# A change to a kernel

A Trainium2 kernel in raw Bass for eight cores. Each change is traced through the code before it is run; then its result is given, and at the end why.

## The inputs

The reference program's inputs, by name, type and shape, before any split over the cores:

~~~text
x: float32 [4, 256, 256]
ctx_1024: float32 [4, 256, 128]
fside_BxSx2_0: float32 [4, 256, 2]
L0_xattn_Wq: float32 [128, 128]
L0_xattn_bq: float32 [128]
L0_xattn_Wk: float32 [128, 128]
L0_xattn_bk: float32 [128]
L0_ffn_gate_weight: float32 [8, 256]
L0_ffn_gate_up_weights: float32 [8, 352, 256]
L0_ffn_down_weights: float32 [8, 256, 176]
L0_ffn_shared_gate_up: float32 [704, 256]
L0_ffn_shared_down: float32 [256, 352]
L1_xattn_Wq: float32 [256, 256]
L1_xattn_Wkv: float32 [128, 512]
L1_xattn_Wout: float32 [256, 256]
L1_xattn_bout: float32 [256]
L1_ffn_gate_w: float32 [256, 8]
L1_ffn_w1: float32 [8, 256, 128]
L1_ffn_b1: float32 [8, 128]
L1_ffn_w2: float32 [8, 128, 256]
L1_ffn_b2: float32 [8, 256]
L1_ffn_shared_w1: float32 [256, 256]
L1_ffn_shared_b1: float32 [256]
L1_ffn_shared_w2: float32 [256, 256]
L1_ffn_shared_b2: float32 [256]
~~~

## The kernel

This version passes the check below. Parts that the changes do not touch are left out, as marked.

~~~python
from contextlib import ExitStack
import concourse.bass as bass
from concourse import mybir
CORES = 8
P = 128
B, S, D = 4, 256, 256
C = 128
KT = S // P
DC = D // P
E = 8
R = E + 1
F0, FS0 = 176, 352
F1, FS1 = 128, 256
N0, N1 = E * F0 + FS0, E * F1 + FS1
NC0, NC1 = -(-N0 // P), N1 // P
SLAB = 3 * P
SLABS = [(lo, min(SLAB, N0 - lo)) for lo in range(0, N0, SLAB)]
H, HD = 32, 8
HALF = HD // 2
SLOT = 32
# ... lines 21 to 27 stand in the diff
ROUND = 12582912.0
PI_BELOW = 3.1415925
GUESS = float(0x5f3759df + (1 << 30) - (1 << 22))
LOWEST, LOWER = -3.0e38, -3.3e38
F32, F16, I32 = mybir.dt.float32, mybir.dt.float16, mybir.dt.int32
ALU = mybir.AluOpType
ACT = mybir.ActivationFunctionType
X = mybir.AxisListType.X
def columns(*parts):
    at, to = {}, 0
# ... lines 38 to 42 left out
TOK, TOK_W = columns(("x", D), ("ident", P), ("pos", 3 * HD), ("freq", 3 * HD), ("phase", 3 * HD),
                     ("gate0", DC * E), ("gate1", DC * E))
ATT, ATT_W = columns(("wkv", 2 * D), ("wq", DC * D), ("wout", DC * D), ("b1T", NC1))
# ... lines 46 to 50 left out
def xattn_moe_kernel(nc, ctx_in, tok_in, att_in, hid0_in, down0_in, w1_in, w2_in, b2_in, bout_in, out):
    with ExitStack() as ctx:
        def sb(name, *shape, dt=F32):
            return ctx.enter_context(nc.sbuf_tensor(name, list(shape), dt))
        def sem(name):
            return ctx.enter_context(nc.semaphore(name))
        bank = ctx.enter_context(nc.psum_tensor("bank", [P, 8, 512], F32))
        ctx_s, tok_s, att_s = sb("ctx_s", P, CTX_W), sb("tok_s", P, TOK_W), sb("att_s", P, ATT_W)
        ctxT, wqT, wkT, bq, bk = (ctx_s[:, CTX[n]] for n in ("ctxT", "wqT", "wkT", "bq", "bk"))
        x, ident, pos, freq, phase = (tok_s[:, TOK[n]] for n in ("x", "ident", "pos", "freq", "phase"))
        gate_w = [tok_s[:, TOK[n]].rearrange("p (k e) -> p k e", k=DC) for n in ("gate0", "gate1")]
        wkv, b1T = att_s[:, ATT["wkv"]], att_s[:, ATT["b1T"]]
        wq, wout = (att_s[:, ATT[n]].rearrange("p (k d) -> p k d", k=DC) for n in ("wq", "wout"))
        hid0_s = sb("hid0_s", P, 2 * DC * N0)
        hid0_h, hid0_l = (sb(n, P, 2 * DC * N0, dt=F16) for n in ("hid0_h", "hid0_l"))
        down0_s = sb("down0_s", P, NC0, D)
        w1_h, w1_l = (sb(n, P, DC, N1, dt=F16) for n in ("w1_h", "w1_l"))
# ... lines 68 to 74 stand in the diff
        norms = "abqc"
        stats, mv, nhalf, newton, rstd, xn, xnT = ({s: sb(f"{n}_{s}", P, w) for s in norms} for n, w in
                                    (("stats", 6), ("mv", 2), ("nhalf", 1), ("newton", 1), ("rstd", 1), ("xn", D), ("xnT", D)))
        xnT_h, xnT_l = ({s: sb(f"{n}_{s}", P, D, dt=F16) for s in "bc"} for n in ("xnT_h", "xnT_l"))
        start, factor = sb("start", P, 1), {s: sb(f"factor_{s}", P, 1) for s in "bc"}
        half_factor, factor2 = sb("half_factor", P, 1), sb("factor2", P, 1)
        guess = {s: sb(f"guess_{s}", P, 1, dt=I32) for s in norms}
        lg, top8, top2, rest, picked, gate_f, comb = ([sb(f"{n}{i}", P, w) for i in range(2)] for n, w in
# ... lines 83 to 88 stand in the diff
        nmax0, sum0, rec0 = sb("nmax0", P, KT), sb("sum0", P, KT), sb("rec0", P, KT)
        att, attT = sb("att", P, KT, S), sb("attT", P, KT, S)
        half, both, act0 = (sb(n, P, 2, SLAB) for n in ("half", "both", "act0"))
        act0T = sb("act0T", P, NC0, P)
        ang, turns, trig = (sb(n, P, 3 * HD) for n in ("ang", "turns", "trig"))
        k_s = sb("k_s", P, KT, D)
# ... lines 95 to 100 left out
        WRING = 4
        weights_of, results_of = WRING * 2 * KT * P, G * P
        late_h, late_l = hid0_h[:].bitcast(F32), hid0_l[:].bitcast(F32)
        wT = late_h[:, 0:weights_of].rearrange("p (i j t q) -> p i j t q", i=WRING, j=2, t=KT)
        oT = late_h[:, weights_of:weights_of + results_of].rearrange("p (g q) -> p g q", q=P)
        orec = sb("orec", P, H)
        attn, attnT, y = (late_l[:, 2 * NC1 * P + i * D:2 * NC1 * P + (i + 1) * D] for i in range(3))
# ... lines 108 to 115 stand in the diff
        slab_loaded = [sem(f"slab_loaded{i}") for i in range(len(SLABS))]
        down0_loaded, w1_loaded, w2_loaded, b2_loaded, bout_loaded = (
            sem(n) for n in ("down0_loaded", "w1_loaded", "w2_loaded", "b2_loaded", "bout_loaded"))
        out_stored = sem("out_stored")
        slots_set, ident16_ready, stir_set = sem("slots_set"), sem("ident16_ready"), sem("stir_set")
        dve_step, pool_step = sem("dve_step"), sem("pool_step")
        xn_ready, xnT_psum, xnT_ready = ({s: sem(f"{n}_{s}") for s in norms}
                                         for n in ("xn_ready", "xnT_psum", "xnT_ready"))
        xnT_high, xnT_low = ({s: sem(f"{n}_{s}") for s in "bc"} for n in ("xnT_high", "xnT_low"))
        hid0_high, hid0_low = ([sem(f"{n}{i}") for i in range(len(SLABS))] for n in ("hid0_high", "hid0_low"))
        w_high, w1_low, w2_low, zero_set = sem("w_high"), sem("w1_low"), sem("w2_low"), sem("zero_set")
# ... lines 127 to 133 stand in the diff
        attT_ready = [sem(f"attT_ready{k}") for k in range(KT)]
        hid0_psum, half_ready, act0_ready, act0T_psum, act0T_ready, y0_psum, xb_ready = (
            sem(n) for n in ("hid0_psum", "half_ready", "act0_ready", "act0T_psum", "act0T_ready", "y0_psum",
                             "xb_ready"))
        ang_ready, trig_ready = sem("ang_ready"), sem("trig_ready")
        k_psum, v_psum, k_ready, v_ready, ka_ready, kaT_psum, kaT_ready = (
            sem(n) for n in ("k_psum", "v_psum", "k_ready", "v_ready", "ka_ready", "kaT_psum", "kaT_ready"))
        kz_ready = [sem(f"kz_ready{k}") for k in range(3)]
        q1_psum, rstd_q_ready, q_ready, qT1_psum, qT1_ready, nat_psum, nmax_ready = (
            sem(n) for n in ("q1_psum", "rstd_q_ready", "q_ready", "qT1_psum", "qT1_ready", "nat_psum", "nmax_ready"))
        qa_ready = [sem(f"qa_ready{k}") for k in range(3)]
        qmT_psum, qmT_ready, lgT_psum, w_ready = (sem(n) for n in ("qmT_psum", "qmT_ready", "lgT_psum", "w_ready"))
        o_psum, oback_psum, attn_ready = (sem(n) for n in ("o_psum", "oback_psum", "attn_ready"))
# ... lines 147 to 155 stand in the diff
        XM = bank[:, 1, 0:D]
        XNT = {s: [bank[:, k, 0:P] for k in ks] for s, ks in (("a", (4, 7)), ("b", (7, 3)), ("q", (2, 0)), ("c", (5, 7)))}
        GATE = [bank[:, 7, 0:E], bank[:, 4, 0:E]]
# ... lines 159 to 165 stand in the diff
            (range(0, G // 4), 6, 7), (range(G // 4, G // 2), 4, 5), (range(G // 2, G), 1, 6))]
        Q_HEADS = [slice(HG * groups[0], HG * (groups[-1] + 1)) for groups, *_ in QUERIES]
        QM_T = bank[:, 7].bitcast(F16)[:, 0:P]
# ... lines 169 to 175 stand in the diff
            return bank[:, 2 * (s % 2) + 1, 0:SLABS[s][1]]
        def act0T_place(s):
            return bank[:, 4 + s % 2, 0:SLAB].rearrange("p (c t) -> p c t", t=P)
        def natural_place(g):
# ... lines 180 to 193 stand in the diff
            nc.tensor.matmul(to, ah, bh, start=first, stop=False)
            nc.tensor.matmul(to, ah, bl, start=False, stop=False)
            return nc.tensor.matmul(to, al, bh, start=False, stop=last)
        def rotate(engine, link, n, src, factor, angles, heads, dst, high_also, ready):
            cols, pairs = slice(heads.start * HD, heads.stop * HD), 2 * (heads.stop - heads.start)
            co, si, to = (a[:, n, cols] for a in (turn_cos, turn_sin, turned))
# ... lines 200 to 207 left out
            cp, sp, tp = (a.rearrange("p (h i a) -> p h i a", i=2, a=HALF) for a in (co, si, to))
# ... lines 209 to 215 left out
            engine.tensor_tensor(parts[:, :, 3 - high_also], whole, parts[:, :, 0], ALU.subtract).then_inc(ready, 1)
        LOW_BY_DVE = ((3, 1), (4, 1))
        PIECES0 = [(s, k) for s in range(len(SLABS)) for k in range(DC)]
        def piece0(s, k):
            lo, n = SLABS[s]
# ... lines 221 to 223 left out
        def _(sp):
            sp.dma_start(ctx_s[:], ctx_in).then_inc(ctx_loaded, 16)
            sp.dma_start(tok_s[:], tok_in).then_inc(tok_loaded, 16)
            sp.dma_start(att_s[:], att_in).then_inc(att_loaded, 16)
            for i, (lo, n) in enumerate(SLABS):
                part = slice(2 * DC * lo, 2 * DC * (lo + n))
                sp.dma_start(hid0_s[:, part], hid0_in[:, part]).then_inc(slab_loaded[i], 16)
            full = N0 // P
            sp.dma_start(down0_s[:, 0:full], down0_in[0:full * P].rearrange("(k p) n -> p k n", p=P)).then_inc(down0_loaded, 16)
            sp.dma_start(down0_s[0:hid0(full), full], down0_in[full * P:N0]).then_inc(down0_loaded, 16)
            sp.dma_start(bout_s[:], bout_in.partition_broadcast(P)).then_inc(bout_loaded, 16)
            sp.dma_start(w1_s[:], w1_in.rearrange("(k p) n -> p k n", p=P)).then_inc(w1_loaded, 16)
            sp.dma_start(w2_s[:], w2_in.rearrange("(k p) n -> p k n", p=P)).then_inc(w2_loaded, 16)
            sp.dma_start(b2_s[:], b2_in).then_inc(b2_loaded, 16)
            sp.wait_ge(slots_set, 2)
            for part, (groups, _) in enumerate(KEYS):
                sp.wait_ge(kaT_ready, part + 1)
                gs = slice(groups[0], groups[-1] + 1)
# ... lines 242 to 248 stand in the diff
        def _(pool):
            g = nc.gpsimd
            steps = [0]
            def link(ins):
                steps[0] += 1
# ... lines 254 to 265 stand in the diff
            g.memset(va[:, :, :, HD + 1:SLOT], 0.0)
            g.memset(va[:, :, :, HD:HD + 1], 1.0).then_inc(slots_set, 1)
            g.memset(kz[:].rearrange("p j g s -> p (j g s)").bitcast(F32), 0.0).then_inc(slots_set, 1)
            for s, k in PIECES0:
                if (s, k) not in LOW_BY_DVE:
                    part = piece0(s, k)
                    pool.wait_ge(hid0_high[s], k + 1)
                    g.tensor_tensor(hid0_l[:, part], hid0_s[:, part], hid0_h[:, part], ALU.subtract).then_inc(hid0_low[s], 1)
# ... lines 274 to 280 left out
            def high_part(n):
                loaded, _, src, high, _ = splits[n]
                pool.wait_ge(loaded, 16)
                g.tensor_tensor(high, src, zero[:].to_broadcast(list(src.shape)), ALU.add).then_inc(w_high, 1)
            def low_part(n):
                _, low, src, high, rest_of = splits[n]
                pool.wait_ge(w_high, n + 1)
                g.tensor_tensor(rest_of, src, high, ALU.subtract).then_inc(low, 1)
            pool.wait_ge(zero_set, 1)
            high_part(0)
            pool.wait_ge(q_ready, 1)
            rotate(g, link, 0, q_s, None, trig[:, 0:HD], Q_HEADS[2], qa, 1, qa_ready[2])
            pool.wait_ge(bout_loaded, 16)
            pool.wait_ge(xb_ready, 1)
            g.tensor_tensor(xb_bout[:], xb[:], bout_s[:], ALU.add).then_inc(base_ready, 1)
            low_part(0)
# ... lines 297 to 303 stand in the diff
        def _(pe):
            mm, tr = nc.tensor.matmul, nc.tensor.transpose
            def stirred(k, times):
                for _ in range(times):
                    mm(bank[:, k, 0:512], stir[:, 0:P], stir[:], start=True, stop=True)
            def turn(s):
# ... lines 310 to 320 stand in the diff
            mm(Q0, wqT, ctxT, start=True, stop=True).then_inc(qk0_psum, 1)
            mm(K0, wkT, ctxT, start=True, stop=True).then_inc(qk0_psum, 1)
            stirred(1, 6)
            pe.wait_ge(q0_ready, 1)
            pe.wait_ge(k0_ready, 1)
            for t in range(KT):
                mm(ENERGY[t], qT0[:, t * P:(t + 1) * P], kT0[:], start=True, stop=True).then_inc(energy_psum, 1)
# ... lines 328 to 333 left out
            pe.wait_ge(xnT_ready["a"], DC)
# ... lines 335 to 343 left out
            def context_values(t):
                mm(V1[:, t], ctxT[:, t * P:(t + 1) * P], wkv[:, D:2 * D], start=True, stop=True).then_inc(v_psum, 1)
            def hidden0(s):
# ... lines 347 to 350 left out
                for w, place in enumerate((gate0_place(s), up0_place(s))):
                    for kind, (rows, weights, weights_ready, rows_ready) in enumerate(kinds):
                        for c in range(DC):
                            if w == 0 and weights_ready is not None:
                                pe.wait_ge(weights_ready, DC)
                            if s == 0 and w == 0 and rows_ready is not None:
                                pe.wait_ge(rows_ready, c + 1)
                            part = weights[:, piece0(s, c)].rearrange("p (w n) -> p w n", w=2)[:, w]
                            last = mm(place, rows["b"][:, c * P:(c + 1) * P], part, start=(kind == 0 and c == 0),
# ... lines 360 to 366 stand in the diff
                if s == 1:
                    pe.wait_ge(k_ready, 1)
                if s >= 2:
                    pe.wait_ge(act0T_ready, s - 1)
                for c in range(-(-n // P)):
                    m = min(P, n - c * P)
                    last = tr(act0T_place(s)[0:m, c], act0[:, s % 2, c * P:c * P + m], ident)
                last.then_inc(act0T_psum, 1)
            def down0(s):
                lo, n = SLABS[s]
# ... lines 377 to 385 left out
            def keys_turn(part):
                groups, place = KEYS[part]
                if part == 0:
                    pe.wait_ge(ka_ready, KT)
                    pe.wait_ge(ident16_ready, 1)
                    pe.wait_ge(comb_ready[0], 1)
# ... lines 392 to 466 left out
            def values(i):
                g, k = i // 2, i % 2
                piece = [n for n, (groups, *_) in enumerate(PIECES) if g in groups][0]
# ... lines 470 to 482 left out
            def back(piece, some):
                groups, _, place = PIECES[piece]
                pe.wait_ge(oT_ready[piece], 1)
# ... lines 486 to 492 left out
            def attn_turn(k):
                pe.wait_ge(attn_ready, (1, len(PIECES))[k])
                tr(ATTN_T[k], attn[:, k * P:(k + 1) * P], ident).then_inc(attnT_psum, 1)
# ... lines 496 to 527 left out
            back(2, PIECES[2][0])
            project(0)
            attn_turn(1)
            project(1)
            def hidden1(n):
                if n == 0:
# ... lines 534 to 541 stand in the diff
                    for k in range(DC):
                        cols, rows = slice(c * P, (c + 1) * P), slice(k * P, (k + 1) * P)
                        last = products(hid1_place(n)[:, i * P:(i + 1) * P], (w1_h[:, k, cols], w1_l[:, k, cols]),
# ... lines 545 to 597 stand in the diff
            def split0(s, k):
                if k == 0:
                    sc.wait_ge(slab_loaded[s], 16)
                copy(hid0_h[:, piece0(s, k)], hid0_s[:, piece0(s, k)]).then_inc(hid0_high[s], 1)
            def turn(s, chunks):
                for c in chunks:
                    sc.wait_ge(xnT_psum[s], c + 1)
                    copy(xnT[s][:, c * P:(c + 1) * P], XNT[s][c]).then_inc(xnT_ready[s], 1)
            sc.wait_ge(slots_set, 1)
            act(spare[:, 1:2], spare[:, 0:1], ACT.Sin)
            sc.wait_ge(tok_loaded, 16)
            copy(ident16[:], ident).then_inc(ident16_ready, 1)
            sc.wait_ge(qk0_psum, 2)
            act(kT0[:], K0, ACT.Identity, bias=bk).then_inc(k0_ready, 1)
            sc.wait_ge(ang_ready, 1)
            act(trig[:], ang[:], ACT.Sin).then_inc(trig_ready, 1)
            act(spare[:, 2:3], spare[:, 0:1], ACT.Exp)
            for t in range(KT):
                sc.wait_ge(nmax0_ready, t + 1)
                act(att[:, t], ENERGY[t], ACT.Exp, bias=nmax0[:, t:t + 1], accum_out=sum0[:, t:t + 1]).then_inc(att_exp, 1)
            turn("a", range(DC))
            split0(0, 0)
            sc.wait_ge(attT_psum, 1)
            copy(attT[:, 0], ATT_T[0]).then_inc(attT_ready[0], 1)
# ... lines 622 to 625 left out
            sc.wait_ge(k_psum, 1)
            copy(k_s[:].rearrange("p t d -> p (t d)"), K1.rearrange("p t d -> p (t d)")).then_inc(k_ready, 1)
            turn_parts("b")
            def take_context_values():
                sc.wait_ge(slots_set, 1)
                sc.wait_ge(v_psum, KT)
# ... lines 632 to 634 left out
            def half0(s):
                sc.wait_ge(hid0_psum, 2 * s + 1)
                if s == 0:
                    sc.wait_ge(half_factor_ready, 1)
                if s >= 2:
                    sc.wait_ge(act0_ready, s - 1)
                act(half[:, s % 2, 0:SLABS[s][1]], gate0_place(s), ACT.Tanh, scale=half_factor[:, 0:1]).then_inc(half_ready, 1)
            def take0(s):
                lo, n = SLABS[s]
                sc.wait_ge(act0T_psum, s + 1)
# ... lines 645 to 649 left out
            def take_keys(part):
                groups, place = KEYS[part]
                sc.wait_ge(kaT_psum, part + 1)
                copy(kaT[:, groups[0]:groups[-1] + 1].rearrange("p g s -> p (g s)"), place).then_inc(kaT_ready, 1)
            split0(2, 1)
            half0(0)
            sc.wait_ge(ntop_ready[0], 1)
            act(gate_f[0][:], lg[0][:], ACT.Exp, bias=ntop[0][:], accum_out=gsum[0][:]).then_inc(gate_done[0], 1)
# ... lines 658 to 675 left out
            sc.wait_ge(rstd_q_ready, 1)
            sc.wait_ge(q1_psum, len(QUERIES))
            act(q_s, QUERIES[2][1], ACT.Identity, scale=rstd["q"][:, 0:1]).then_inc(q_ready, 1)
            def take_queries(k):
                groups, _, place = QUERIES[k]
                sc.wait_ge(qT1_psum, k + 1)
                copy(qT1[:, groups[0]:groups[-1] + 1].rearrange("p g q -> p (g q)"), place).then_inc(qT1_ready, 1)
            def take_max_turn(g):
                sc.wait_ge(qmT_psum, g + 1)
                copy(qmT[:, g], QM_T).then_inc(qmT_ready, 1)
            def weights(i):
                sc.wait_ge(lgT_psum, i + 1)
                if i >= WRING:
                    sc.wait_ge(o_psum, i - WRING + 1)
                act(wT[:, i % WRING].rearrange("p j t q -> p (j t q)"), logits_place(i).rearrange("p j t q -> p (j t q)"),
                    ACT.Exp, scale=SCALE).then_inc(w_ready, 1)
# ... lines 692 to 698 left out
                    take_max_turn(g + 1)
                weights(2 * g + 1)
            groups, place, _ = PIECES[-1]
            sc.wait_ge(o_psum, 2 * G)
            copy(oT[:, groups[0]:groups[-1] + 1].rearrange("p g q -> p (g q)"), place).then_inc(oT_ready[-1], 1)
            for k in range(DC):
# ... lines 705 to 727 stand in the diff
            steps = [0]
            def link(ins):
                steps[0] += 1
                ins.then_inc(dve_step, 1)
                dve.wait_ge(dve_step, steps[0])
            def settle():
                v.memset(spare_v[:], 0.0)
            def moments(s, src):
                link(v.bn_stats(stats[s][:], src))
                settle()
                link(v.bn_aggr(mv[s][:], stats[s][:]))
            def half_variance(s):
                link(v.tensor_scalar(nhalf[s][:], mv[s][:, 1:2], EPS, -0.5, ALU.add, ALU.mult))
            def lessened(s, by):
                link(v.tensor_scalar(nhalf[s][:], nhalf[s][:], by[:, 0:1], by[:, 0:1], ALU.mult, ALU.mult))
            def guess_root(s, to):
                link(v.tensor_scalar(guess[s][:], nhalf[s][:].bitcast(I32), 1, None, ALU.logical_shift_right))
                link(v.tensor_scalar(to[:].bitcast(I32), guess[s][:], -1.0, GUESS, ALU.mult, ALU.add))
            def newton_step(s, to):
                link(v.tensor_scalar(newton[s][:], to[:], to[:, 0:1], nhalf[s][:, 0:1], ALU.mult, ALU.mult))
                link(v.scalar_tensor_tensor(to[:], newton[s][:], 1.5, to[:], ALU.add, ALU.mult))
            def centred(s, src):
                v.tensor_scalar(xn[s][:], src, mv[s][:, 0:1], None, ALU.subtract).then_inc(xn_ready[s], 1)
            def scaled(s, src, by):
                v.tensor_scalar(xn[s][:], src, mv[s][:, 0:1], by[:, 0:1], ALU.subtract, ALU.mult).then_inc(xn_ready[s], 1)
            def turn_low(s):
                for c in range(DC):
                    dve.wait_ge(xnT_high[s], c + 1)
                    cols = slice(c * P, (c + 1) * P)
                    v.tensor_tensor(xnT_l[s][:, cols], XNT[s][c], xnT_h[s][:, cols], ALU.subtract).then_inc(xnT_low[s], 1)
            def split0(s, k):
                part = piece0(s, k)
                dve.wait_ge(hid0_high[s], k + 1)
                v.tensor_tensor(hid0_l[:, part], hid0_s[:, part], hid0_h[:, part], ALU.subtract).then_inc(hid0_low[s], 1)
            def gated(s):
# ... lines 763 to 784 stand in the diff
            link(v.tensor_tensor(ang[:], ang[:], phase, ALU.add))
            link(v.tensor_scalar(turns[:], ang[:], 1.0 / (TWO_PI_HI + TWO_PI_LO), ROUND, ALU.mult, ALU.add))
            link(v.tensor_scalar(turns[:], turns[:], -ROUND, None, ALU.add))
            for part in (TWO_PI_HI, TWO_PI_LO):
                link(v.scalar_tensor_tensor(ang[:], turns[:], -part, ang[:], ALU.mult, ALU.add))
            v.tensor_scalar(ang[:], ang[:], PI_BELOW, -PI_BELOW, ALU.min, ALU.max).then_inc(ang_ready, 1)
            dve.wait_ge(qk0_psum, 1)
            v.tensor_scalar(qT0[:], Q0, bq, None, ALU.add).then_inc(q0_ready, 1)
# ... lines 793 to 797 left out
            for t in range(KT):
                dve.wait_ge(att_exp, t + 1)
                link(v.reciprocal(rec0[:, t:t + 1], sum0[:, t:t + 1]))
                v.tensor_scalar(att[:, t], att[:, t], rec0[:, t:t + 1], None, ALU.mult).then_inc(att_ready, 1)
# ... lines 802 to 811 left out
            half_variance("b")
            lessened("b", rstd["a"])
            guess_root("b", factor["b"])
            newton_step("b", factor["b"])
            turn_low("b")
            for _ in range(2):
# ... lines 818 to 824 stand in the diff
            v.scalar_tensor_tensor(comb[0][:, 0:E], gate_f[0][:], grec_f[:, 0:1], picked[0][:], ALU.mult, ALU.mult).then_inc(comb_ready[0], 1)
            dve.wait_ge(comb_ready[0], 1)
            for s, (lo, n) in enumerate(SLABS):
                if s >= 1:
                    gated(s)
                dve.wait_ge(hid0_psum, 2 * s + 2)
# ... lines 831 to 841 left out
            v.tensor_tensor(xb[:], xa[:], Y0, ALU.add).then_inc(xb_ready, 1)
# ... lines 843 to 854 left out
            def take_values(piece):
                groups, place, _ = PIECES[piece]
                dve.wait_ge(o_psum, 2 * (groups[-1] + 1))
                v.tensor_copy(oT[:, groups[0]:groups[-1] + 1].rearrange("p g q -> p (g q)"), place).then_inc(oT_ready[piece], 1)
            def divide(piece):
                groups, _, place = PIECES[piece]
                hs = slice(HG * groups[0], HG * (groups[-1] + 1))
                slots = place.rearrange("p (h s) -> p h s", s=SLOT)
                dve.wait_ge(oback_psum, piece + 1)
                link(v.reciprocal(orec[:, hs], slots[:, :, HD]))
                v.tensor_tensor(attn[:].rearrange("p (h d) -> p h d", d=HD)[:, hs], slots[:, :, 0:HD],
                                orec[:, hs].unsqueeze(2).to_broadcast([P, HG * len(groups), HD]), ALU.mult).then_inc(attn_ready, 1)
# ... lines 867 to 929 stand in the diff
    from concourse.bass_utils import run_bass_kernel_spmd
    i = {k: np.asarray(a) for k, a in inputs.items()}
    def stacked(experts, shared):
        return np.concatenate([experts.reshape(E * F0, D), shared])
    def by_partition(a):
# ... lines 935 to 958 left out
    def own(core):
        b, rows = core * P // S, slice(core * P % S, core * P % S + P)
# ... lines 961 to 975 left out
    done = run_bass_kernel_spmd(nc, given, core_ids=list(range(CORES))).results
    return np.concatenate([r["out_dram"] for r in done]).reshape(B, S, D)
~~~

## The check

Each version is built for the chip and then run in the instruction-level simulator with its race detector on. The run must end, and the outputs must be finite and agree with the reference within bounds. A version can fail by a data race, a semaphore race, a deadlock, NaN or inf, wrong values, a read of memory that it has not written, or a refusal by the build. The simulator fills memory that was never written with NaN and refuses most reads of bytes that still belong to an earlier tile. The race detector takes semaphore waits and drains, with what follows from them, as order. Queue order serves between TensorE's matmuls and transposes, except in the row-tile case below; on another engine it does not order a compute instruction's write after an earlier compute instruction's read, whatever the distance. It also counts as data races, when nothing orders them, two engines on one PSUM bank and 32-partition quadrant, reads included; two matmuls from different row tiles of one tiling mode into one bank and quadrant; and two Pool instructions in which different Q7 cores both read or both write the same 16 partitions, the cores being counted from each operand's start partition. A wait on an engine's compute instruction covers its earlier compute instructions. Most reads of SBUF or PSUM bytes last written under another tensor's name are refused, padding included.

## Change 1, to the kernel above

~~~diff
--- before.py
+++ after.py
@@ -21,7 +21,6 @@
 MAXROW = 3 * HD
 HG = P // SLOT
 G = H // HG
-YE_PLACES = 4
 SCALE = float(HD) ** -0.5
 EPS = 1e-5
 TWO_PI_HI, TWO_PI_LO = 6.28125, 0.0019353071795864769
@@ -68,7 +67,7 @@
         w2_h, w2_l = (sb(n, P, NC1, D, dt=F16) for n in ("w2_h", "w2_l"))
         w1_s, w2_s = sb("w1_s", P, DC, N1), sb("w2_s", P, NC1, D)
         b2_s, bout_s = sb("b2_s", R, D), sb("bout_s", P, D)
-        zero, ones = sb("zero", P, 1), sb("ones", P, P)
+        zero = sb("zero", P, 1)
         stir = sb("stir", P, 512, dt=F16)
         ident16, spare, spare_v = sb("ident16", P, P, dt=F16), sb("spare", P, 4), sb("spare_v", P, 1)
         xa, xb, xb_bout, xc = (sb(n, P, D) for n in ("xa", "xb", "xb_bout", "xc"))
@@ -83,6 +82,9 @@
                                                   (("lg", E), ("top8", 8), ("top2", 8), ("rest", E), ("picked", E),
                                                    ("gate_f", E), ("comb", R)))
         grec_f = sb("grec_f", P, 1)
+        sum_c, less_c, square_c, eps_c = (sb(n, P, 1) for n in (
+            "sum_c", "less_c", "square_c", "eps_c"))
+        gate_h, gate_l = (sb(n, P, DC, E, dt=F16) for n in ("gate_h", "gate_l"))
         ntop, gsum, grec = ([sb(f"{n}{i}", P, 1) for i in range(2)] for n in ("ntop", "gsum", "grec"))
         combT = sb("combT", R, P)
         qT0, kT0 = sb("qT0", P, S), sb("kT0", P, S)
@@ -108,8 +110,7 @@
         q_s = late_l[:, 2 * NC1 * P + 3 * D:2 * NC1 * P + 3 * D + D // 2]
         attnT = attnT.rearrange("p (k q) -> p k q", k=DC)
         hid1 = late_h[:, 0:NC1 * P].rearrange("p (c t) -> p c t", t=P)
-        y_odd = late_h[:, NC1 * P:NC1 * P + D]
-        diag, row = (late_h[:, weights_of + results_of + i * P:weights_of + results_of + (i + 1) * P] for i in range(2))
+        row = late_h[:, weights_of + results_of:weights_of + results_of + P]
         act1T, act1T_h, act1T_l = (a.rearrange("p (c t) -> p c t", t=P) for a in (
             late_l[:, 0:NC1 * P], hid0_l[:, 2 * NC1 * P:3 * NC1 * P], hid0_l[:, 3 * NC1 * P:4 * NC1 * P]))
         ctx_loaded, tok_loaded, att_loaded = sem("ctx_loaded"), sem("tok_loaded"), sem("att_loaded")
@@ -127,7 +128,8 @@
         gate_psum, ntop_ready, gate_done, comb_ready = (
             [sem(f"{n}{i}") for i in range(2)] for n in ("gate_psum", "ntop_ready", "gate_done", "comb_ready"))
         combT_psum, combT_ready = sem("combT_psum"), sem("combT_ready")
-        shared1_psum, shared1_added = sem("shared1_psum"), sem("shared1_added")
+        sum_ready, square_ready, factor_ready, gate_split, gelu_done, rows_psum, y2_psum, late_high, late_low = (
+            sem(n) for n in ("sum_ready", "square_ready", "factor_ready", "gate_split", "gelu_done", "rows_psum", "y2_psum", "late_high", "late_low"))
         qk0_psum, q0_ready, k0_ready, energy_psum, nmax0_ready, att_exp, att_ready = (
             sem(n) for n in ("qk0_psum", "q0_ready", "k0_ready", "energy_psum", "nmax0_ready", "att_exp", "att_ready"))
         attT_psum, xm_psum, half_factor_ready = sem("attT_psum"), sem("xm_psum"), sem("half_factor_ready")
@@ -147,9 +149,8 @@
         oT_ready = [sem(f"oT_ready{k}") for k in range(3)]
         attnT_psum, attnT_ready, y1_psum, base_ready = (
             sem(n) for n in ("attnT_psum", "attnT_ready", "y1_psum", "base_ready"))
-        ones_set, diag_ready, row_psum, row_ready, hid1_psum, hid1_ready, act1T_ready, act1T_high, act1T_low, ye_psum, y_ready = (
-            sem(n) for n in ("ones_set", "diag_ready", "row_psum", "row_ready", "hid1_psum", "hid1_ready", "act1T_ready", "act1T_high",
-                             "act1T_low", "ye_psum", "y_ready"))
+        row_psum, row_ready, hid1_psum, hid1_ready, act1T_ready, act1T_high, act1T_low, y_ready = (
+            sem(n) for n in ("row_psum", "row_ready", "hid1_psum", "hid1_ready", "act1T_ready", "act1T_high", "act1T_low", "y_ready"))
         Q0, K0 = bank[:, 0, 0:S], bank[:, 3, 0:S]
         ENERGY = [bank[:, 1, 0:S], bank[:, 2, 0:S]]
         ATT_T = [bank[:, 0, 0:S], bank[:, 3, 0:S]]
@@ -159,7 +160,7 @@
         K1, V1 = (bank[:, k].rearrange("p (t d) -> p t d", t=KT) for k in (5, 6))
         Y0, Y1 = bank[:, 6, 0:D], bank[:, 5, 0:D]
         ATTN_T = [bank[:, 7, 0:P], bank[:, 4, 0:P]]
-        COMB_T = bank[0:R, 7, 0:P]
+        COMB_T = bank[0:R, 4, 0:P]
         KEYS = [(groups, bank[:, k].bitcast(F16)[:, 0:len(groups) * S]) for groups, k in (
             (range(0, G // 4), 7), (range(G // 4, G // 2), 5), (range(G // 2, G), 3))]
         QUERIES = [(groups, bank[:, k, 0:len(groups) * HG * HD], bank[:, kT].bitcast(F16)[:, 0:len(groups) * P]) for groups, k, kT in (
@@ -169,7 +170,7 @@
         PIECES = ((range(0, G // 2), bank[:, 6], bank[:, 2]),
                   (range(G // 2, G - 2), bank[:, 0, 0:2 * P], bank[:, 3, 0:2 * P]),
                   (range(G - 2, G), bank[:, 1, 0:2 * P], bank[:, 6, 0:2 * P]))
-        SHARED1 = bank[:, 6, 0:D]
+        Y2 = bank[:, 6, 0:D]
         def gate0_place(s):
             return bank[:, 2 * (s % 2), 0:SLABS[s][1]]
         def up0_place(s):
@@ -180,14 +181,16 @@
             return bank[:, 2 * (g % 2):2 * (g % 2) + 2].rearrange("p k (j s) -> p (k j) s", s=S)
         def logits_place(i):
             return bank[:, 4 + i % 2].rearrange("p (j t q) -> p j t q", j=2, t=KT)
-        PIECES1 = [slice(lo, min(lo + 2, NC1)) for lo in (0, *range(1, NC1, 2))]
-        PIECES1[0] = slice(0, 1)
+        SHARED_PIECES = NC1 - E
+        PIECES1 = [slice(n, n + 1) for n in range(SHARED_PIECES)]
+        PIECES1 += [slice(n, n + 2) for n in range(SHARED_PIECES, NC1 - 2, 2)]
+        PIECES1 += [slice(n, n + 1) for n in range(NC1 - 2, NC1)]
+        LATE = len(PIECES1) - 2
         ROW = bank[:, 3, 0:P]
+        ROWS = bank[:, 2:4].rearrange("p k (e t) -> p (k e) t", t=P)
         def hid1_place(n):
             piece = PIECES1[n]
             return bank[:, (0, 1, 7, 5)[n % 4], 0:(piece.stop - piece.start) * P]
-        def ye_place(e):
-            return bank[:, 2 + e % YE_PLACES, 0:D]
         ORDER1 = list(range(E, NC1)) + list(range(E))
         def products(to, stationary, moving, first, last):
             (ah, al), (bh, bl) = stationary, moving
@@ -242,7 +245,7 @@
                 for j in range(HG):
                     r = slice(SLOT * j, SLOT * (j + 1))
                     sp.dma_start(kz[r, j, gs], kaT[r, gs]).then_inc(kz_ready[part], 16)
-            sp.wait_ge(y_ready, E + 1)
+            sp.wait_ge(y_ready, 1)
             sp.dma_start(out, y[:]).then_inc(out_stored, 16)
             sp.wait_ge(out_stored, 16)
         @block.gpsimd
@@ -254,12 +257,10 @@
                 ins.then_inc(pool_step, 1)
                 pool.wait_ge(pool_step, steps[0])
             g.memset(stir[:], 1.0).then_inc(stir_set, 1)
-            for i in range(2):
-                g.memset(top2[i][:], LOWEST)
+            g.memset(top2[0][:], LOWEST)
             g.memset(spare[:], 0.0)
             g.memset(zero[:], 0.0).then_inc(zero_set, 1)
-            g.memset(ones[:], 1.0).then_inc(ones_set, 1)
-            g.memset(comb[1][:], 1.0)
+            g.memset(comb[1][:], 2.0)
             g.memset(qa[:, :, MAXROW:SLOT], 0.0)
             g.memset(ka[:, :, :, MAXROW + 1:SLOT], 0.0)
             g.memset(ka[:, :, :, MAXROW:MAXROW + 1], 1.0)
@@ -297,7 +298,7 @@
             for n in range(1, len(splits)):
                 high_part(n)
                 low_part(n)
-            for n, piece in enumerate(PIECES1):
+            for n, piece in enumerate(PIECES1[:LATE]):
                 pool.wait_ge(act1T_high, n + 1)
                 g.tensor_tensor(act1T_l[:, piece], act1T[:, piece], act1T_h[:, piece], ALU.subtract).then_inc(act1T_low, 1)
         @block.tensor
@@ -310,11 +311,17 @@
                 pe.wait_ge(xn_ready[s], 1)
                 for c in range(DC):
                     tr(XNT[s][c], xn[s][:, c * P:(c + 1) * P], ident).then_inc(xnT_psum[s], 1)
-            def gate(s, layer):
-                pe.wait_ge(xnT_ready[s], DC)
+            def gate0():
+                pe.wait_ge(xnT_ready["b"], DC)
                 for c in range(DC):
-                    last = mm(GATE[layer], xnT[s][:, c * P:(c + 1) * P], gate_w[layer][:, c], start=(c == 0), stop=(c == DC - 1))
-                last.then_inc(gate_psum[layer], 1)
+                    last = mm(GATE[0], xnT["b"][:, c * P:(c + 1) * P], gate_w[0][:, c], start=(c == 0), stop=(c == DC - 1))
+                last.then_inc(gate_psum[0], 1)
+            def gate1():
+                pe.wait_ge(gate_split, 2)
+                for c in range(DC):
+                    rows = slice(c * P, (c + 1) * P)
+                    last = products(GATE[1], (xnT_h["c"][:, rows], xnT_l["c"][:, rows]), (gate_h[:, c], gate_l[:, c]), c == 0, c == DC - 1)
+                last.then_inc(gate_psum[1], 1)
             pe.wait_ge(stir_set, 1)
             stirred(1, 6)
             pe.wait_ge(ctx_loaded, 16)
@@ -360,7 +367,7 @@
                                       stop=(kind == len(kinds) - 1 and c == DC - 1))
                     last.then_inc(hid0_psum, 1)
                     if s == 0 and w == 0:
-                        gate("b", 0)
+                        gate0()
             def turn0(s):
                 lo, n = SLABS[s]
                 pe.wait_ge(act0_ready, s + 1)
@@ -534,8 +541,6 @@
                     pe.wait_ge(w1_low, DC)
                     pe.wait_ge(xnT_high["c"], DC)
                     pe.wait_ge(xnT_low["c"], DC)
-                if n == 2:
-                    pe.wait_ge(xnT_ready["c"], DC)
                 if n >= 4:
                     pe.wait_ge(hid1_ready, n - 3)
                 for i, c in enumerate(ORDER1[PIECES1[n]]):
@@ -545,53 +550,58 @@
                                         (xnT_h["c"][:, rows], xnT_l["c"][:, rows]), k == 0, k == DC - 1)
                 last.then_inc(hid1_psum, 1)
             def factor_row():
-                pe.wait_ge(ones_set, 1)
-                pe.wait_ge(diag_ready, 1)
-                mm(ROW, ones[:], diag[:], start=True, stop=True).then_inc(row_psum, 1)
-            def down1(i):
-                c = ORDER1[i]
-                if i == 0:
+                pe.wait_ge(factor_ready, 1)
+                tr(ROW, factor["c"][:].to_broadcast([P, P]), ident).then_inc(row_psum, 1)
+            def weight_rows():
+                pe.wait_ge(comb_ready[1], 1)
+                pe.wait_ge(row_ready, 1)
+                for x in range(E):
+                    last = tr(ROWS[:, x], comb[1][:, x:x + 1].to_broadcast([P, P]), ident)
+                last.then_inc(rows_psum, 1)
+                tr(COMB_T, comb[1][:], ident).then_inc(combT_psum, 1)
+            def down1(n):
+                if n == 0:
                     pe.wait_ge(w2_low, 2)
-                for n, piece in enumerate(PIECES1):
-                    if i == piece.start:
-                        pe.wait_ge(act1T_low, n + 1)
-                if c == 1:
-                    pe.wait_ge(row_ready, 1)
-                if YE_PLACES <= c < E:
-                    pe.wait_ge(y_ready, c - YE_PLACES + 1)
-                last = products(SHARED1 if c >= E else ye_place(c), (act1T_h[:, i], act1T_l[:, i]), (w2_h[:, c], w2_l[:, c]),
-                                c <= E, c < E)
-                if c < E:
-                    last.then_inc(ye_psum, 1)
+                if n < LATE:
+                    pe.wait_ge(act1T_low, n + 1)
+                else:
+                    pe.wait_ge(late_low, n - LATE + 1)
+                for i in range(PIECES1[n].start, PIECES1[n].stop):
+                    c = ORDER1[i]
+                    last = products(Y2, (act1T_h[:, i], act1T_l[:, i]), (w2_h[:, c], w2_l[:, c]), i == 0, i == NC1 - 1)
+                if n == len(PIECES1) - 1:
+                    last.then_inc(y2_psum, 1)
+            def biases():
+                pe.wait_ge(b2_loaded, 16)
+                pe.wait_ge(combT_ready, 1)
+                mm(Y2, combT[:], b2_s[:], start=False, stop=False)
             stirred(0, 9)
             turn("c")
             stirred(0, 4)
             hidden1(0)
+            gate1()
+            hidden1(1)
             factor_row()
-            hidden1(1)
             hidden1(2)
-            gate("c", 1)
             hidden1(3)
+            weight_rows()
             hidden1(4)
             down1(0)
             hidden1(5)
             down1(1)
-            for i in range(NC1 - E, NC1):
-                down1(i)
-                if ORDER1[i] == 1:
-                    pe.wait_ge(comb_ready[1], 1)
-                    tr(COMB_T, comb[1][:], ident).then_inc(combT_psum, 1)
-                if ORDER1[i] == E // 2:
-                    pe.wait_ge(b2_loaded, 16)
-                    pe.wait_ge(combT_ready, 1)
-                    mm(SHARED1, combT[:], b2_s[:], start=False, stop=True).then_inc(shared1_psum, 1)
+            hidden1(6)
+            biases()
+            for n in range(SHARED_PIECES, len(PIECES1)):
+                down1(n)
         @block.scalar
         def _(sc):
             act, copy = nc.scalar.activation, nc.scalar.copy
-            def turn_parts(s):
+            def turn_high(s):
                 for c in range(DC):
                     sc.wait_ge(xnT_psum[s], c + 1)
                     copy(xnT_h[s][:, c * P:(c + 1) * P], XNT[s][c]).then_inc(xnT_high[s], 1)
+            def turn_parts(s):
+                turn_high(s)
                 for c in range(DC):
                     sc.wait_ge(xnT_low[s], c + 1)
                     copy(xnT[s][:, c * P:(c + 1) * P], XNT[s][c]).then_inc(xnT_ready[s], 1)
@@ -705,23 +715,38 @@
                 sc.wait_ge(attnT_psum, k + 1)
                 copy(attnT[:, k], ATTN_T[k]).then_inc(attnT_ready, 1)
             act(spare[:, 3:4], spare[:, 0:1], ACT.Gelu)
-            turn_parts("c")
-            def router():
-                sc.wait_ge(ntop_ready[1], 1)
-                act(gate_f[1][:], lg[1][:], ACT.Tanh, bias=ntop[1][:]).then_inc(gate_done[1], 1)
-            for n, piece in enumerate(PIECES1):
-                if n == len(PIECES1) // 2:
-                    router()
-                if n == len(PIECES1) - 1:
-                    sc.wait_ge(combT_psum, 1)
-                    copy(combT[:], COMB_T).then_inc(combT_ready, 1)
+            sc.wait_ge(sum_ready, 1)
+            act(xnT["c"][:], xc[:], ACT.Square, scale=rstd["q"][:, 0:1], bias=less_c[:], accum_out=square_c[:]).then_inc(square_ready, 1)
+            turn_high("c")
+            sc.wait_ge(row_psum, 1)
+            copy(row[:], ROW).then_inc(row_ready, 1)
+            def gelu(n):
                 sc.wait_ge(hid1_ready, n + 1)
-                for i in range(piece.start, piece.stop):
+                to, done = (act1T, act1T_ready) if n < SHARED_PIECES else (hid1, gelu_done)
+                for i in range(PIECES1[n].start, PIECES1[n].stop):
                     c = ORDER1[i]
-                    last = act(act1T[:, i], hid1[:, i], ACT.Gelu, bias=b1T[:, c:c + 1])
-                last.then_inc(act1T_ready, 1)
+                    last = act(to[:, i], hid1[:, i], ACT.Gelu, bias=b1T[:, c:c + 1])
+                last.then_inc(done, 1)
+            def high1(n):
+                piece = PIECES1[n]
                 sc.wait_ge(act1T_ready, n + 1)
                 copy(act1T_h[:, piece], act1T[:, piece]).then_inc(act1T_high, 1)
+            gelu(0)
+            high1(0)
+            sc.wait_ge(ntop_ready[1], 1)
+            act(gate_f[1][:], lg[1][:], ACT.Tanh, bias=ntop[1][:], scale=factor["c"][:, 0:1]).then_inc(gate_done[1], 1)
+            gelu(1)
+            high1(1)
+            gelu(2)
+            sc.wait_ge(combT_psum, 1)
+            nc.scalar.mul(combT[:], COMB_T, 0.5).then_inc(combT_ready, 1)
+            gelu(3)
+            high1(2)
+            gelu(4)
+            high1(3)
+            gelu(5)
+            high1(4)
+            gelu(6)
         @block.vector
         def _(dve):
             v = nc.vector
@@ -763,22 +788,30 @@
                 n = SLABS[s][1]
                 dve.wait_ge(half_ready, s + 1)
                 link(v.scalar_tensor_tensor(both[:, s % 2, 0:n], half[:, s % 2, 0:n], 1.0, gate0_place(s), ALU.add, ALU.mult))
-            def top_two(i, meanwhile):
-                dve.wait_ge(gate_psum[i], 1)
-                link(v.tensor_scalar(lg[i][:], GATE[i], factor["bc"[i]][:, 0:1], None, ALU.mult))
+            def top_two0(meanwhile):
+                dve.wait_ge(gate_psum[0], 1)
+                link(v.tensor_scalar(lg[0][:], GATE[0], factor["b"][:, 0:1], None, ALU.mult))
                 settle()
-                link(v.max(top8[i][:], lg[i][:]))
+                link(v.max(top8[0][:], lg[0][:]))
                 settle()
-                if i == 0:
-                    v.tensor_scalar(ntop[0][:], top8[0][:, 0:1], -1.0, None, ALU.mult).then_inc(ntop_ready[0], 1)
-                else:
-                    link(v.tensor_tensor(gsum[1][:], top8[1][:, 0:1], top8[1][:, 1:2], ALU.add))
-                    v.tensor_scalar(ntop[1][:], gsum[1][:], -0.5, None, ALU.mult).then_inc(ntop_ready[1], 1)
+                v.tensor_scalar(ntop[0][:], top8[0][:, 0:1], -1.0, None, ALU.mult).then_inc(ntop_ready[0], 1)
                 meanwhile()
-                link(v.tensor_copy(top2[i][:, 0:2], top8[i][:, 0:2]))
+                link(v.tensor_copy(top2[0][:, 0:2], top8[0][:, 0:2]))
                 settle()
-                link(v.match_replace(rest[i][:], top2[i][:], lg[i][:], LOWER))
-                link(v.tensor_tensor(picked[i][:], rest[i][:], lg[i][:], ALU.not_equal))
+                link(v.match_replace(rest[0][:], top2[0][:], lg[0][:], LOWER))
+                link(v.tensor_tensor(picked[0][:], rest[0][:], lg[0][:], ALU.not_equal))
+            def top_two1():
+                dve.wait_ge(gate_psum[1], 1)
+                link(v.tensor_copy(lg[1][:], GATE[1]))
+                settle()
+                link(v.max(top8[1][:], lg[1][:]))
+                settle()
+                link(v.tensor_tensor(gsum[1][:], top8[1][:, 0:1], top8[1][:, 1:2], ALU.add))
+                v.tensor_scalar(ntop[1][:], gsum[1][:], -0.5, factor["c"][:, 0:1], ALU.mult, ALU.mult).then_inc(ntop_ready[1], 1)
+                link(v.memset(top8[1][:, 2:8], LOWEST))
+                settle()
+                link(v.match_replace(rest[1][:], top8[1][:], lg[1][:], LOWER))
+                link(v.tensor_tensor(picked[1][:], rest[1][:], lg[1][:], ALU.not_equal))
             dve.wait_ge(slots_set, 1)
             dve.wait_ge(tok_loaded, 16)
             link(v.tensor_tensor(ang[:], pos, freq, ALU.mult))
@@ -818,7 +851,7 @@
                 newton_step("b", factor["b"])
             v.tensor_scalar(half_factor[:], factor["b"][:], 0.5, None, ALU.mult).then_inc(half_factor_ready, 1)
             link(v.tensor_tensor(factor2[:], factor["b"][:], factor["b"][:], ALU.mult))
-            top_two(0, meanwhile=lambda: gated(0))
+            top_two0(meanwhile=lambda: gated(0))
             dve.wait_ge(gate_done[0], 1)
             link(v.reciprocal(grec[0][:], gsum[0][:]))
             link(v.tensor_tensor(grec_f[:], grec[0][:], factor2[:], ALU.mult))
@@ -867,63 +900,73 @@
             for g in range(G):
                 dve.wait_ge(nat_psum, g + 1)
                 v.tensor_reduce(qa[:, HG * g:HG * (g + 1), MAXROW], natural_place(g), X, ALU.max, negate=True).then_inc(nmax_ready, 1)
+            v.tensor_copy(gate_h[:], gate_w[1]).then_inc(gate_split, 1)
+            link(v.tensor_tensor(eps_c[:], rstd["q"][:], rstd["q"][:], ALU.mult))
+            dve.wait_ge(gate_split, 1)
+            v.tensor_tensor(gate_l[:], gate_w[1], gate_h[:], ALU.subtract).then_inc(gate_split, 1)
+            link(v.tensor_scalar(eps_c[:], eps_c[:], -0.5 * EPS, None, ALU.mult))
             for piece in range(len(PIECES) - 1):
                 take_values(piece)
             for piece in range(len(PIECES)):
                 divide(piece)
             dve.wait_ge(base_ready, 1)
             dve.wait_ge(y1_psum, 1)
-            link(v.tensor_tensor(xc[:], xb_bout[:], Y1, ALU.add))
-            moments("c", xc[:])
-            half_variance("c")
-            guess_root("c", start)
-            scaled("c", xc[:], start)
-            lessened("c", start)
-            link(v.tensor_scalar(factor["c"][:], nhalf["c"][:], 1.5, None, ALU.add))
-            newton_step("c", factor["c"])
+            link(v.scalar_tensor_tensor(xc[:], Y1, 1.0, xb_bout[:], ALU.mult, ALU.add, accum_out=sum_c[:]))
+            v.tensor_scalar(less_c[:], sum_c[:], -1.0 / D, rstd["q"][:, 0:1], ALU.mult, ALU.mult).then_inc(sum_ready, 1)
+            dve.wait_ge(sum_ready, 1)
+            v.tensor_scalar(xn["c"][:], xc[:], rstd["q"][:, 0:1], less_c[:, 0:1], ALU.mult, ALU.add).then_inc(xn_ready["c"], 1)
+            dve.wait_ge(square_ready, 1)
+            link(v.tensor_scalar(nhalf["c"][:], square_c[:], -0.5 / D, eps_c[:, 0:1], ALU.mult, ALU.add))
+            guess_root("c", factor["c"])
+            def narrower_step(last):
+                link(v.scalar_tensor_tensor(newton["c"][:], factor["c"][:], nhalf["c"][:, 0:1], factor["c"][:], ALU.mult, ALU.mult))
+                ins = v.scalar_tensor_tensor(factor["c"][:], newton["c"][:], 1.5, factor["c"][:], ALU.add, ALU.mult)
+                if last:
+                    ins.then_inc(factor_ready, 1)
+                    dve.wait_ge(factor_ready, 1)
+                else:
+                    link(ins)
+            narrower_step(False)
             turn_low("c")
-            newton_step("c", factor["c"])
-            v.tensor_scalar(diag[:], ident, factor["c"][:, 0:1], None, ALU.mult).then_inc(diag_ready, 1)
-            dve.wait_ge(row_psum, 1)
-            v.tensor_copy(row[:], ROW).then_inc(row_ready, 1)
-            dve.wait_ge(row_ready, 1)
+            narrower_step(False)
+            narrower_step(True)
+            top_two1()
             def normed(n):
                 piece = PIECES1[n]
                 dve.wait_ge(hid1_psum, n + 1)
                 v.tensor_tensor(hid1[:, piece], hid1_place(n).rearrange("p (c t) -> p c t", t=P),
                                 row[:].unsqueeze(1).to_broadcast([P, piece.stop - piece.start, P]), ALU.mult).then_inc(hid1_ready, 1)
+            def weighted(n):
+                piece = PIECES1[n]
+                rows = ROWS[:, piece.start - SHARED_PIECES:piece.stop - SHARED_PIECES]
+                dve.wait_ge(gelu_done, n - SHARED_PIECES + 1)
+                v.scalar_tensor_tensor(act1T[:, piece], hid1[:, piece], 0.5, rows, ALU.mult, ALU.mult).then_inc(act1T_ready, 1)
+            def split1(n):
+                piece = PIECES1[n]
+                dve.wait_ge(act1T_ready, n + 1)
+                v.tensor_copy(act1T_h[:, piece], act1T[:, piece]).then_inc(late_high, 1)
+                dve.wait_ge(late_high, n - LATE + 1)
+                v.tensor_tensor(act1T_l[:, piece], act1T[:, piece], act1T_h[:, piece], ALU.subtract).then_inc(late_low, 1)
+            dve.wait_ge(row_ready, 1)
             normed(0)
             normed(1)
-            normed(2)
-            top_two(1, meanwhile=lambda: normed(3))
-            link(v.tensor_scalar(picked[1][:], picked[1][:], 0.5, None, ALU.mult))
             dve.wait_ge(gate_done[1], 1)
             v.scalar_tensor_tensor(comb[1][:, 0:E], gate_f[1][:], 1.0, picked[1][:], ALU.add, ALU.mult).then_inc(comb_ready[1], 1)
-            def add(e):
-                total = y_odd if e % 2 else y
-                dve.wait_ge(ye_psum, e + 1)
-                if e == 0:
-                    dve.wait_ge(comb_ready[1], 1)
-                if e >= 2:
-                    dve.wait_ge(y_ready, e - 1)
-                if e == 1:
-                    v.tensor_scalar(y_odd[:], ye_place(e), comb[1][:, e:e + 1], None, ALU.mult).then_inc(y_ready, 1)
-                else:
-                    v.scalar_tensor_tensor(total[:], ye_place(e), comb[1][:, e:e + 1], (xc if e == 0 else total)[:],
-                                           ALU.mult, ALU.add).then_inc(y_ready, 1)
+            normed(2)
+            normed(3)
+            dve.wait_ge(rows_psum, 1)
+            weighted(2)
             normed(4)
-            add(0)
+            weighted(3)
             normed(5)
-            add(1)
-            for e in range(2, E - 1):
-                add(e)
-            dve.wait_ge(shared1_psum, 1)
-            dve.wait_ge(y_ready, E - 2)
-            v.tensor_tensor(y_odd[:], y_odd[:], SHARED1, ALU.add).then_inc(shared1_added, 1)
-            dve.wait_ge(shared1_added, 1)
-            add(E - 1)
-            dve.wait_ge(y_ready, E)
-            v.tensor_tensor(y[:], y[:], y_odd[:], ALU.add).then_inc(y_ready, 1)
+            weighted(4)
+            normed(6)
+            weighted(5)
+            split1(5)
+            weighted(6)
+            split1(6)
+            dve.wait_ge(y2_psum, 1)
+            v.tensor_tensor(y[:], xc[:], Y2, ALU.add).then_inc(y_ready, 1)
 def kernel(**inputs):
     import numpy as np
     import concourse.bacc as bacc
~~~

### Trace

1. The hunks in order:
 - `YE_PLACES`, `ones`, `y_odd`, `diag`, `SHARED1` go. `sum_c`, `less_c`, `square_c`, `eps_c`, `gate_h`, `gate_l` come, and `row` moves down to `weights_of + results_of`.
 - Nine semaphores are added. `shared1_*`, `ones_set`, `diag_ready`, `ye_psum` go.
 - `COMB_T` moves from bank 7 to bank 4. `Y2` is bank 6, and `ROWS` is banks 2 and 3.
 - `PIECES1` is rebuilt, with `SHARED_PIECES` and `LATE`.
 - SP waits `y_ready` 1. Pool sets `comb[1]` to 2.0 and splits only `PIECES1[:LATE]`.
 - PE: `gate0`, `gate1`, a transposing `factor_row`, `weight_rows`, one accumulation in `Y2`, `biases`.
 - ACT: Square with a sum, `turn_high`, the `row` copy, `gelu`/`high1`, a halved `combT`.
 - DVE: a new norm "c", `top_two1`, `weighted`, `split1`, one final add.

2. Indices. N1 = 8*128 + 256 = 1280 and NC1 = 10, so `SHARED_PIECES` = 2. `PIECES1` is 0:1, 1:2, 2:4, 4:6, 6:8, 8:9, 9:10, seven pieces, with `LATE` = 5. `ORDER1` is 8, 9, 0..7, so slot i >= 2 holds expert i-2, which `ROWS[:, piece.start - SHARED_PIECES:...]` matches. The hidden banks by n are 0, 1, 7, 5, 0, 1, 7.

3. Views. `late_h` has 2*2*1760/2 = 3520 words. `row` is 3072:3200, past `wT` (2048) and `oT` (1024). `hid1` is 0:1280. In `late_l`, `act1T` is 0:1280, its halves fill 1280:2560, and `y` is 3072:3328. Nothing live overlaps.

4. Norm "c". `xc` and `sum_c` are linked, then `less_c` = -mean*rq raises `sum_ready`, which both DVE and ACT await. `xn` = rq*(xc - mean). ACT sums the square of the same value into `square_c`. `nhalf` = -0.5/D*square_c - 0.5*EPS*rq², which is -0.5*rq²*(var+EPS). The factor then gives exactly rstd/rq, so xn*factor is the wanted norm. Three Newton steps match norm "b".
 Is `rstd["q"]` ready? Its writer is in lines left out. ACT waits `rstd_q_ready` before `q_ready`; Pool's `rotate` into `qa` waits `q_ready`. The PE wait that links this to `nat_psum` is also in lines left out, so the printed lines show no disorder.
 `xnT["c"]` takes the Square's output; its old readers, `gate("c", 1)` and the "c" parts copy, are gone.

5. Operand legality. `v.scalar_tensor_tensor(xc[:], Y1, 1.0, xb_bout[:], ..., accum_out=sum_c[:])` has one PSUM tensor and one SBUF tensor, within the one-PSUM-input limit in the Trainium skill's PSUM page. The VectorE page describes accumulator outputs in general; the Trainium skill does not say whether this builder call takes one, so some risk remains. `to_broadcast([P, P])` as a transpose input is a step-0 free dimension with the partition step unchanged. in.T gives out[i, j] = factor[j], the row needed. Nothing shown forbids it.

6. Banks.
 - Bank 3: `ROW` is written after `factor_ready`. The old reader, `divide(1)`, is covered by `attn_turn(1)` waiting `attn_ready` 3. ACT's `copy(row[:], ROW)` raises `row_ready`, and `weight_rows` waits it before overwriting bank 3.
 - Bank 4: DVE's linked copy of `GATE[1]` precedes `comb_ready[1]`, which `weight_rows` waits before `COMB_T`. Earlier, ACT read `ATTN_T[1]`; its release is through `attnT_ready`, with PE's wait in lines left out.
 - Banks 5 and 7: `hidden1(0)` waits `xnT_high` and `xnT_low` at 2, so the readers of both `XNT["c"]` halves are done before `hidden1(2)` and `hidden1(3)`. During the split, DVE follows ACT chunk by chunk, each chunk in its own bank.
 - Reuse: `hidden1(4)`, (5), (6) wait `hid1_ready` 1, 2, 3, which are `normed` 0, 1, 2.
 - Banks 2 and 3 are read by `weighted` after `rows_psum`, which sits on the eighth transpose; PE does not write them again.

7. Accumulation in `Y2`. First is i == 0, in `down1(0)`; `biases()` adds after `down1(1)`, start False; the last is i == 9. No other group uses bank 6 meanwhile, so its bits hold. The earlier reader of bank 6, `divide(2)`, is behind `attn_ready` 3. `y2_psum` rises once, after piece 6.

8. Does `act1T_ready`, raised by both ACT and DVE, race? ACT makes 1 and 2 from `gelu(0)` and `gelu(1)`, each followed by its `high1` wait. DVE's first increment is in `weighted(2)`, which waits `gelu_done` 1 from `gelu(2)`, issued after ACT passed the wait for 2. From then only DVE increments: `weighted` 2..6 gives 3..7. `high1(2..4)` wait 3..5 and `split1` waits 6 and 7. No other increment can meet those waits.

9. Other counts. `gelu_done` runs 1..5 for n = 2..6, and `weighted(n)` waits n-1. `act1T_high` and `act1T_low` run 1..5. `late_high` and `late_low` run 1, 2. `gate_split` reaches 2, both by DVE.

10. Deadlock, run by hand. DVE finishes `top_two1` after `gate1`; PE needs only `factor_ready` for `factor_row`, then does `hidden1(2)` and (3). ACT copies `row`. DVE does `normed(0)`, `normed(1)`; ACT does `gelu(0)`, `high1(0)`, tanh, `gelu(1)`, `high1(1)`. DVE makes `comb[1]`, then `normed(2)`, `normed(3)`; PE makes the rows and `COMB_T`; ACT does `gelu(2)`, `combT`, `gelu(3)`.
 Middle: `weighted(2)` releases `high1(2)`. `normed(4)` needs `hidden1(4)`, free since `normed(0)`. `normed(5)` needs `down1(0)`, which needs Pool's first low part, already fed.
 End: `weighted(4)` needs `gelu(4)`, fed by `normed(4)`. `normed(6)` needs `hidden1(6)` after `down1(1)`. `gelu(6)` then feeds `weighted(6)`, `split1(6)`, `down1(6)`. No cycle.

11. Router values. Column 8 of `comb[1]` is 2.0; `combT` takes 0.5, giving 1 for the shared bias. The others are (tanh+1)*picked, halved in both `combT` and `weighted`. Logits stay unscaled; scale=factor and ntop = -0.5*sum*factor restore the tanh argument. The positive factor leaves the ranking alone. `top8[1][:, 2:8]` is set to `LOWEST` after the linked `max`; `gsum` reads only columns 0 and 1, so match_replace picks two. fp16 high and low parts lose about 2^-22, too little to expect a changed choice.

12. Same-engine reuse on DVE. Each rewrite of `newton`, `factor`, `eps_c`, `lg` and `top8` follows a linked or awaited access. In `split1`, `act1T_h` is awaited through `late_high`. ACT's in-place gelu waits `hid1_ready`, and DVE then waits `gelu_done`. `y` is written once, and SP waits for it.

13. No fault is found. The riskiest new access is `weight_rows` overwriting bank 3 after ACT's read, closed by `pe.wait_ge(row_ready, 1)`. What remains is the builder's acceptance of the accumulator output and of the broadcast transpose input. The forecast is a pass.

Verdict before the run: it passes the check (chance of passing: 79 in 100).

### Result

The version passed the check. It also gave the right result on a Trainium2 chip.

## Why change 1 passed

A near version failed with a semaphore race:

~~~text
SemaphoreRace: DVE (I-1331) increments semaphore 226:act1T_high from 5 to 6 and is not ordered after Pool (I-176)'s wait for it >= 5, which can be met by Activation (I-1009) (incremented it to 5) and also by this update: on hardware the wait may pass after either.
~~~

From that version to this one:

~~~diff
--- before.py
+++ after.py
@@ -129,6 +129,6 @@
             [sem(f"{n}{i}") for i in range(2)] for n in ("gate_psum", "ntop_ready", "gate_done", "comb_ready"))
         combT_psum, combT_ready = sem("combT_psum"), sem("combT_ready")
-        sum_ready, square_ready, factor_ready, gate_split, gelu_done, rows_psum, y2_psum = (
-            sem(n) for n in ("sum_ready", "square_ready", "factor_ready", "gate_split", "gelu_done", "rows_psum", "y2_psum"))
+        sum_ready, square_ready, factor_ready, gate_split, gelu_done, rows_psum, y2_psum, late_high, late_low = (
+            sem(n) for n in ("sum_ready", "square_ready", "factor_ready", "gate_split", "gelu_done", "rows_psum", "y2_psum", "late_high", "late_low"))
         qk0_psum, q0_ready, k0_ready, energy_psum, nmax0_ready, att_exp, att_ready = (
             sem(n) for n in ("qk0_psum", "q0_ready", "k0_ready", "energy_psum", "nmax0_ready", "att_exp", "att_ready"))
@@ -563,5 +563,8 @@
                 if n == 0:
                     pe.wait_ge(w2_low, 2)
-                pe.wait_ge(act1T_low, n + 1)
+                if n < LATE:
+                    pe.wait_ge(act1T_low, n + 1)
+                else:
+                    pe.wait_ge(late_low, n - LATE + 1)
                 for i in range(PIECES1[n].start, PIECES1[n].stop):
                     c = ORDER1[i]
@@ -942,7 +945,7 @@
                 piece = PIECES1[n]
                 dve.wait_ge(act1T_ready, n + 1)
-                v.tensor_copy(act1T_h[:, piece], act1T[:, piece]).then_inc(act1T_high, 1)
-                dve.wait_ge(act1T_high, n + 1)
-                v.tensor_tensor(act1T_l[:, piece], act1T[:, piece], act1T_h[:, piece], ALU.subtract).then_inc(act1T_low, 1)
+                v.tensor_copy(act1T_h[:, piece], act1T[:, piece]).then_inc(late_high, 1)
+                dve.wait_ge(late_high, n - LATE + 1)
+                v.tensor_tensor(act1T_l[:, piece], act1T[:, piece], act1T_h[:, piece], ALU.subtract).then_inc(late_low, 1)
             dve.wait_ge(row_ready, 1)
             normed(0)
~~~

The version holds because the high and low halves of the last two pieces of `act1T` signal on semaphores of their own. The place most easily broken is the hand-over from ACT and Pool, which split pieces 0 to 4, to DVE, which splits pieces 5 and 6.

ACT's `high1(4)` raises `act1T_high` to 5, and Pool's last `pool.wait_ge(act1T_high, n + 1)` in `PIECES1[:LATE]` waits for 5. In the near version DVE's `split1(5)` raised the same semaphore to 6 behind `act1T_ready` alone, which says nothing about Pool having passed its wait, nor about ACT having made its increment to 5. The message names exactly that: DVE (I-1331) from 5 to 6, against Pool (I-176)'s wait for >= 5, which ACT (I-1009) also meets.

Here `v.tensor_copy(act1T_h[:, piece], act1T[:, piece]).then_inc(late_high, 1)` leaves only ACT's increments on `act1T_high`. The subtraction raises `late_low`, and `pe.wait_ge(late_low, n - LATE + 1)` waits for 1 and 2, so only Pool raises `act1T_low`.

`act1T_ready` still has two producers. It stays sound because DVE's first increment follows `gelu_done` 1, which ACT raises after passing its wait for 2; each later ACT wait, 3 to 5, needs DVE's own count. The deciding rule is the check's semaphore-race rule, as the message applies it.

The trace in hindsight. The forecast was right. Steps 8 and 9 decide it: the first clears the two producers of `act1T_ready`, the second counts `act1T_high` and `act1T_low` to 5 and `late_high` and `late_low` to 2. Recounted, they hold; step 9 gives the counts without stating that each of the four has one producing engine, the point the near version got wrong.

One clause is false, without effect on the verdict: step 4 calls the "c" parts copy an old reader of `xnT["c"]`, but `copy(xnT[s][:, c * P:(c + 1) * P], XNT[s][c])` writes it. That copy is gone for "c" in any case.

Steps 4 and 6 rest partly on left-out lines, for `rstd["q"]` and for the release of `ATTN_T[1]`. Step 5 left open the accumulator output and the broadcast transpose input; the result settles both, as the build accepted them and the values were right in the simulator and on the chip.

To carry over. When a change moves part of a loop's work to another engine, check for each semaphore whether the new increments are ordered, for every wait that the old producer's counts can meet, after that wait or after the increments it counts; if after neither, add that order with a wait or give them their own semaphore.
